# A change to a kernel

A Trainium2 kernel in raw Bass. Each change is traced through the code before it is run; then its result is given, and at the end why.

## The inputs

From the reference program:

~~~python
kernel_name = 'mk_gnn_preln_d2_gnn_r8_20d13c'
~~~

The reference program's inputs, by name, type and shape:

~~~text
x: float32 [1250, 512]
src: int32 [20000]
dst: int32 [20000]
L0_gnn_norm1_g: float32 [512]
L0_gnn_norm1_b: float32 [512]
L0_gnn_norm2_g: float32 [512]
L0_gnn_norm2_b: float32 [512]
L0_gnn_W_conv: float32 [512, 512]
L0_gnn_b_conv: float32 [512]
L0_gnn_Wq: float32 [512, 512]
L0_gnn_Wk: float32 [512, 512]
L0_gnn_Wv: float32 [512, 512]
L0_gnn_Wo: float32 [512, 512]
L0_gnn_proj: float32 [256, 64]
L1_gnn_eps: float32 []
L1_gnn_W1: float32 [512, 1024]
L1_gnn_b1: float32 [1024]
L1_gnn_g1: float32 [1024]
L1_gnn_be1: float32 [1024]
L1_gnn_W2: float32 [1024, 512]
L1_gnn_b2: float32 [512]
L1_gnn_g2: float32 [512]
L1_gnn_be2: float32 [512]
~~~

## The kernel

This version passes the check below. Parts that the changes do not touch are left out, as marked.

~~~python
from contextlib import ExitStack
import concourse.bass as bass
from concourse import mybir
F32 = mybir.dt.float32
F32R = mybir.dt.float32r
F16 = mybir.dt.float16
F8 = mybir.dt.float8e4
I32 = mybir.dt.int32
U8 = mybir.dt.uint8
ALU = mybir.AluOpType
ACT = mybir.ActivationFunctionType
AX = mybir.AxisListType
P = 128
KIB = 1024
N, D, HID, E = 1250, 512, 1024, 20000
# ... lines 16 to 18 left out
T = 10
L = N // T
FB = D // P
HB = HID // P
CH = 125
NCH = E // CH
G = 8
Q = 4
W = 50
NW = N // W
CODES = T * W
BIG = 16
COLS = [(0, 418), (418, 416), (834, 416)]
NC = len(COLS)
# ... lines 33 to 35 left out
assert all(d * WIN_MUL >> WIN_SHIFT == d // W and d * TILE_MUL >> TILE_SHIFT == d // L for d in range(N))
assert NCH == 160 and L * T == N and W * NW == N and CODES <= 512 and BIG * CH <= 2048
PARAMS = [("n1g", FB), ("n1b", FB), ("n2g", FB), ("n2b", FB), ("bc", FB),
          ("b1", HB), ("g1", HB), ("be1", HB), ("b2", FB), ("g2", FB), ("be2", FB)]
NPAR = sum(n for _, n in PARAMS)
PAR0 = {}
# ... lines 42 to 52 stand in the diff
        if c + 1 < NC:
            out += [("A", f, c + 1) for f in range(FB)]
        out += [("C", f, c) for f in range(FB)]
    return out
CONV = conv_order()
A1_FIRST = [(f, c) for f in (0, 1) for c in range(NC)]
A1_REST = [(f, c) for c in range(NC) for f in (2, 3)]
def plan_banks():
    place, used = {}, [0] * 8
    def take(name, bank):
        place[name] = (bank, used[bank])
        used[bank] += 1
# ... lines 65 to 77 stand in the diff
        take(f"B{f}{c}", n)
    for i in range(T):
        take(f"x{i}", 6)
        take(f"g{i}", 7)
    for n, (f, c) in enumerate(A1_REST):
        take(f"B{f}{c}", n)
    n = 6
    for b in range(HB):
        for c in range(NC):
            take(f"Z{b}{c}", n % 8)
# ... lines 88 to 96 left out
PLACE = plan_banks()
OUT_TILES = [(0, 4), (4, 8), (8, 10)]
class Own:
    def __init__(self, eng, sem):
        self.eng, self.sem, self.n = eng, sem, 0
    def mark(self, ins):
        self.n += 1
        ins.then_inc(self.sem, 1)
        return self.n
    def after(self, n):
        self.eng.wait_ge(self.sem, n)
    def step(self, ins):
        self.after(self.mark(ins))
def gnn_kernel(nc, x, src, dst, params, eps, w_conv, wq, wk, wv, wo, proj, w1, w2, out):
    with ExitStack() as ctx:
        sems = {}
        def sem(name):
            if name not in sems:
                sems[name] = ctx.enter_context(nc.semaphore(name))
            return sems[name]
        def place(name, shape, dt, kib):
            pad = nc.sbuf_tensor(name + "_at", [P, int(kib * KIB)], U8)
            pad.__enter__()
            it = nc.sbuf_tensor(name, shape, dt)
            t = it.__enter__()
            it.__exit__(None, None, None)
            pad.__exit__(None, None, None)
            return t
        iota_code = place("iota_code", [P, CODES], F16, 0.25)
        iota_lane = place("iota_lane", [P, P, G], F16, 1.25)
        ones16 = place("ones16", [P, P], F16, 3.25)
        zeros16 = place("zeros16", [P, CODES], F16, 3.5)
        ident = place("ident", [P, P], F32, 4.5)
        chunk_down = place("chunk_down", [NW, NCH], F32, 5)
        chunk_up = place("chunk_up", [NW, NCH], F32, 5.625)
        par = place("par", [P, NPAR], F32, 6.25)
        half2 = place("half2", [P, 2], F32, 6.5)
        minus_half = place("minus_half", [P, T], F32, 6.53125)
# ... lines 135 to 140 stand in the diff
        rng_f = place("rng_f", [1, 4, NW], F32, 7)
        red = place("red", [NW, 2], F32, 7.40625)
        wm = place("wm", [P, 2, 2], F32, 7.4375)
        st_row = place("st_row", [L, 2, 6], F32, 7.46875)
        att255 = place("att255", [P, FB], F32, 7.5625)
        st_f = place("st_f", [P, HB, NC, 6], F32, 86.25)
# ... lines 147 to 155 left out
        kmax1 = place("kmax1", [P, HEADS], F32, 87.4375)
        kmaxall = place("kmaxall", [P, HEADS], F32, 87.46875)
        nbk = place("nbk", [P, HEADS, 2], F32, 87.5)
        nbq = place("nbq", [P, HEADS, 2], F32, 87.5625)
# ... lines 160 to 166 stand in the diff
        hh = place("hh", [L, T, D], F16, 45)
        hl = place("hl", [L, T, D], F16, 55)
        hT = place("hT", [P, FB, N], F32, 65)
        S = place("S", [CH, P, NCH + G], F16, 88)
        ring = place("ring", [CH, G, CODES], F16, 130)
        tqk = place("tqk", [P, 2, FB, MAXN], F32, 138)
        sq = place("sq", [P, 2, FB, MAXN], F32, 146)
        wA = place("wA", [P, FB, D], F32, 154)
        wB = place("wB", [P, FB, D], F32, 162)
# ... lines 176 to 178 left out
        hring = place("hring", [L, 3, D], F32, 182.25)
# ... lines 180 to 191 left out
        slo = place("slo", [CH, NCH + G], F16, 206.4375)
# ... lines 193 to 197 left out
        rdb = place("rdb", [P, N], F32, 138)
        indb = place("indb", [P, N], F32, 143)
# ... lines 200 to 217 left out
        banks = [ctx.enter_context(nc.psum_tensor(f"bank{i}", [P, 512], F32)) for i in range(8)]
        full = [sem(f"full{i}") for i in range(8)]
        free = [sem(f"free{i}") for i in range(8)]
        def open_group(eng, name):
            bank, turn = PLACE[name]
            if turn:
                eng.wait_ge(free[bank], turn)
            return banks[bank]
        def close_group(ins, name):
            ins.then_inc(full[PLACE[name][0]], 1)
        def read_group(eng, name):
            bank, turn = PLACE[name]
            eng.wait_ge(full[bank], turn + 1)
            return banks[bank]
        def free_group(ins, name):
            ins.then_inc(free[PLACE[name][0]], 1)
# ... lines 234 to 238 left out
        def w_t(w):
            return w.rearrange("(k p) n -> p k n", p=P)
# ... lines 241 to 243 left out
        def _(sp):
            for a, d in enumerate((dst_t, src_t)):
                sp.dma_start(edge[:, a, 0, :], d[0:P, :]).then_inc(sem("d_edge"), 16)
            sp.wait_ge(sem("s_epad"), 1)
            for a, d in enumerate((dst_t, src_t)):
                sp.dma_start(edge[0:NCH - P, a, 1, :], d[P:NCH, :]).then_inc(sem("d_edge"), 16)
# ... lines 250 to 264 stand in the diff
            for half in range(2):
                sp.dma_start(x1[:, 5 * half:5 * half + 5, :],
                             x_t[5 * half:5 * half + 5].rearrange("t l d -> l t d")).then_inc(sem(f"d_x1{half}"), 16)
            sp.wait_ge(full[PLACE["C32"][0]], PLACE["C32"][1] + 1)
            sp.dma_start(w1_s[:], w_t(w1)[:, 0:2, :]).then_inc(sem("d_w1"), 16)
            sp.wait_ge(sem("s_w1"), 1)
            sp.dma_start(w1_s[:], w_t(w1)[:, 2:4, :]).then_inc(sem("d_w1"), 16)
            sp.wait_ge(sem("s_w1"), 2)
            sp.dma_start(w20_s[:], w_t(w2)[:, :, 0:P]).then_inc(sem("d_w20"), 16)
            sp.wait_ge(full[PLACE["Z72"][0]], PLACE["Z72"][1] + 1)
            sp.dma_start(w2_s[:], w_t(w2)[:, :, P:]).then_inc(sem("d_w2"), 16)
            for f in range(FB):
                sp.wait_ge(sem("s_out"), 3 * (f + 1))
                sp.dma_start(out_t[:, :, f * P:(f + 1) * P], x1[:, :, f * P:(f + 1) * P])\
                  .then_inc(sem("d_out"), 16)
            sp.wait_ge(sem("d_out"), 16 * FB)
        @block.gpsimd
        def _(pool):
# ... lines 283 to 298 left out
            pool.memset(code[:, NCH:], -1e6).then_inc(c, 1)
            pool.memset(slo[:, NCH:], -1.0).then_inc(c, 1)
            pool.memset(minus_half[:], -0.5).then_inc(c, 1)
            pool.memset(ones16[:], 1.0).then_inc(c, 1)
# ... lines 303 to 312 left out
            pool.dma_start(eps_col[:], eps.broadcast_to([P, 1])).then_inc(sem("d_par"), 16)
# ... lines 314 to 318 left out
            def row_scales(i, n, done):
# ... lines 320 to 322 left out
                pool.tensor_scalar(b, ln_tmp[:, 1, i:i + n], -1.0, None, ALU.mult).then_inc(done, 1)
# ... lines 324 to 329 left out
            def low_rows(i, rows, h_done, base):
                pool.wait_ge(sem(h_done), base + i + 1)
                pool.tensor_tensor(hl[:, i, :], rows[:, i % 3, :], hh[:, i, :], ALU.subtract)\
                    .then_inc(sem("s_hl"), 1)
            for pair in range(T // 2):
                pool.wait_ge(sem("s_mv"), pair + 1)
                row_scales(2 * pair, 2, sem("s_rs"))
                if pair:
                    low_rows(2 * pair - 2, hring, "s_hh", 0)
# ... lines 339 to 345 stand in the diff
                        pool.wait_ge(sem("s_kmax"), 1 + h0 // 4)
                        pool.partition_all_reduce(kmaxall[:, h0:h0 + 4], kmax1[:, h0:h0 + 4], P,
                                                  bass.bass_isa.ReduceOp.max).then_inc(sem("s_kall"), 1)
                        for h in range(h0, h0 + 4):
                            pool.wait_ge(free[PLACE[f"UK{h}"][0]], PLACE[f"UK{h}"][1] + 1)
                            pool.tensor_scalar(kf[:, h % 4], kf[:, h % 4], 1.0 / 16, KEPS, ALU.mult, ALU.add)\
                                .then_inc(sem("s_kf"), 1)
                    if name[:2] == "UQ":
                        h = int(name[2])
                        pool.wait_ge(free[PLACE[name][0]], PLACE[name][1] + 1)
# ... lines 356 to 360 left out
            pool.tensor_tensor(wc_lo[:], wA[:], wc_hi[:].bitcast(F32), ALU.subtract).then_inc(sem("s_wc"), 1)
# ... lines 362 to 417 left out
        def _(act):
            def copy(o, i, scale=1.0):
                return act.activation(o, i, ACT.Copy, scale=scale)
            def rows_T(i):
# ... lines 422 to 428 stand in the diff
                    act.wait_ge(sem("s_hl"), i - 2)
                    act.wait_ge(full[PLACE[f"hT{i - 3}"][0]], PLACE[f"hT{i - 3}"][1] + 1)
                act.activation(hring[:, i % 3, :], xring[:, i % 4, :], ACT.Relu,
# ... lines 432 to 443 stand in the diff
                elif name[0] == "V":
                    nt = int(name[1])
                    act.wait_ge(sem("s_vones"), 1)
                    ps = read_group(act, name)
                    free_group(copy(vaug[:, nt, :, 0:DH], ps[:].rearrange("p (h d) -> p h d", h=HEADS)), name)
                elif name in ("Q0", "Q1", "K0", "K1"):
                    a, f = "QK".index(name[0]), 2 * int(name[1])
                    ps = read_group(act, name)[:].rearrange("p (f n) -> p f n", f=2)
                    copy(tqk[:, a, f:f + 2, :], ps, SCALE).then_inc(sem("s_tqk"), 1)
                    free_group(act.activation(sq[:, a, f:f + 2, :], ps, ACT.Square, scale=SCALE), name)
                elif name in ("UK3", "UK7"):
                    h0 = 0 if name == "UK3" else 4
                    act.wait_ge(sem("s_nbk"), 1 + h0 // 4)
                    if h0:
                        act.wait_ge(full[PLACE["KV1"][0]], PLACE["KV1"][1] + 1)
# ... lines 459 to 465 left out
                elif name[:2] == "UQ":
                    h = int(name[2])
                    act.wait_ge(sem("s_nbq"), h + 1)
                    if h >= 2:
                        act.wait_ge(full[PLACE[f"QT{h - 2}"][0]], PLACE[f"QT{h - 2}"][1] + 1)
# ... lines 471 to 478 left out
                elif name[:2] == "QT":
                    h = int(name[2])
                    if h >= 2:
                        o = f"O{(h - 2) // 2}"
                        act.wait_ge(full[PLACE[o][0]], PLACE[o][1] + 1)
                    ps = read_group(act, name)
                    free_group(copy(qfT[:, h % 2], ps[:].rearrange("p (m n) -> p m n", m=2)), name)
                elif name[:2] == "AT":
                    nt = int(name[2])
# ... lines 488 to 508 stand in the diff
            n = 0
            for kind, f, ci in CONV:
                if kind == "A":
                    c0, w = COLS[ci]
                    act.wait_ge(sem("s_agf"), n + 1)
                    copy(agg_hi[:, f, c0:c0 + w], aggf[:, n % 4, 0:w]).then_inc(sem("s_agh"), 1)
# ... lines 515 to 526 left out
            for i in range(T):
                act.wait_ge(sem("s_rsb"), i + 1)
                if i >= 3:
                    act.wait_ge(sem("s_x1h"), i - 2)
                    act.wait_ge(full[7], PLACE[f"g{i - 3}"][1] + 1)
# ... lines 532 to 539 left out
            def high_agg1(order):
                nonlocal n
                for f, ci in order:
                    c0, w = COLS[ci]
                    act.wait_ge(sem("s_agf1"), n + 1)
                    copy(agg_hi[:, f, c0:c0 + w], aggf[:, n % 4, 0:w]).then_inc(sem("s_agh1"), 1)
                    n += 1
            high_agg1(A1_FIRST)
            for half in range(2):
                act.wait_ge(sem("d_w1"), 16 * (half + 1))
                copy(w1_hi[:, 2 * half:2 * half + 2, :], w1_s[:]).then_inc(sem("s_w1h"), 1)
# ... lines 551 to 562 left out
            for b in range(HB):
# ... lines 564 to 568 left out
                if b == 1:
                    act.wait_ge(sem("d_w20"), 16)
                    copy(w20_hi[:], w20_s[:]).then_inc(sem("s_w2h"), 1)
            z_norm(HB - 1)
            act.wait_ge(sem("d_w2"), 16)
            copy(w2_hi[:], w2_s[:]).then_inc(sem("s_w2h"), 1)
# ... lines 575 to 579 left out
            def u_norm(f):
                act.wait_ge(sem("s_bnu"), f + 1)
                if f >= 2:
                    act.wait_ge(full[PLACE[f"out{f - 2}2"][0]], PLACE[f"out{f - 2}2"][1] + 1)
# ... lines 584 to 593 left out
        def _(dve):
# ... lines 595 to 607 left out
            ps = read_group(dve, "codes")
            own.mark(dve.tensor_copy(code[:, 0:NCH], ps[0:CH, 0:NCH]))
            n_slo = dve.tensor_copy(slo[:, 0:NCH], ps[0:CH, NCH:2 * NCH])
            free_group(n_slo, "codes")
            ps = read_group(dve, "ranges")
            own.step(dve.tensor_scalar(sel[:, 0, :], ps[0:NW, 0:NCH], win_of_lane[:, 0:1], None, ALU.is_le))
            ins = dve.scalar_tensor_tensor(sel[:, 1, :], ps[0:NW, NCH:2 * NCH], win_of_lane[:, 0:1],
                                           sel[:, 0, :], ALU.is_ge, ALU.mult)
            free_group(ins, "ranges")
            dve.wait_ge(free[PLACE["ranges"][0]], PLACE["ranges"][1] + 1)
# ... lines 618 to 639 stand in the diff
            own.step(dve.tensor_scalar(rng_f[:, 1, :], rng_f[:, 0, :], float(NCH - 1), None, ALU.min))
            own.step(dve.scalar_tensor_tensor(rng_f[:, 2, :], rng_f[:, 1, :], 1.0, row[:, 1, :], ALU.add, ALU.max))
            own.mark(dve.tensor_copy(ranges[:, :, 0], rng_f[:, 1, :]))
            own.mark(dve.tensor_copy(ranges[:, :, 1], rng_f[:, 2, :]))
# ... lines 644 to 659 stand in the diff
                    free_group(dve.tensor_copy(diag[:], ps[:, 0:32].rearrange("p (a h n) -> p a h n", a=2, h=HEADS)), name)
                    dve.wait_ge(free[PLACE["DG"][0]], PLACE["DG"][1] + 1)
                elif name[:2] == "UK":
                    h = int(name[2])
                    ps = read_group(dve, name)
                    own.mark(dve.tensor_reduce(kmax[:, h, :], ps[:].rearrange("p (n m) -> p n m", n=2), AX.X, ALU.max))
                    if h % 4 == 3:
                        own.after(own.n)
                        own.step(dve.tensor_tensor(kmax1[:, h - 3:h + 1], kmax[:, h - 3:h + 1, 0],
                                                   kmax[:, h - 3:h + 1, 1], ALU.max))
                        dve.sem_inc(sem("s_kmax"), 1)
# ... lines 671 to 675 left out
                elif name[:2] == "UQ":
# ... lines 677 to 679 left out
                    dve.scalar_tensor_tensor(nbq[:, h, :], diag[:, 0, h, :], -1.0, qmax[:, h, :],
                                             ALU.mult, ALU.subtract).then_inc(sem("s_nbq"), 1)
                elif name[0] == "O":
                    g = int(name[1])
                    ps = read_group(dve, name)[:, 0:4 * (DH + 1)].rearrange("p (h n d) -> p h n d", h=2, n=2)
                    z = zden[:, :, :].rearrange("p a (h n) -> p a h n", h=2)
                    own.step(dve.tensor_scalar(z[:, 0], ps[:, :, :, DH], KEPS, None, ALU.add))
                    own.step(dve.reciprocal(z[:, 1], z[:, 0]))
                    for h in range(2):
                        o = attn[:, :, (2 * g + h) * DH:(2 * g + h + 1) * DH]
# ... lines 690 to 695 stand in the diff
                    if g == 0:
                        own.step(dve.tensor_scalar(neg_bc[:], pcol("bc", 0, FB), -1.0, None, ALU.mult))
                    own.step(dve.tensor_copy(att255[:, g:g + 2], ps[:, :, MAXN - 1]))
                    for f in (g, g + 1):
                        dve.scalar_tensor_tensor(hT[:, f, 0:MAXN], ps[:, f - g, :], pcol("bc", f),
                                                 hT[:, f, 0:MAXN], ALU.add, ALU.add)
                        ins = own.mark(dve.tensor_scalar(hT[:, f, MAXN:], hT[:, f, MAXN:], att255[:, f:f + 1],
# ... lines 703 to 708 stand in the diff
            lo_r, hi_r = dve.alloc_register("first_chunk"), dve.alloc_register("last_chunk")
# ... lines 710 to 720 stand in the diff
                            dve.reg_add(taken, taken, Q)
                            dve.wait_ge(sem("s_slot"), dve.snap(taken, min_val=Q, max_val=1 << 20))
                        ins = dve.tensor_scalar(ring[:, j, :], iota_code[0:CH], code[:, bass.ds(i + j, 1)],
                                                float(-CODES * t), ALU.subtract, ALU.is_equal)
                        if j % Q == Q - 1:
                            ins.then_inc(sem("s_hot"), 1)
                dve.reg_sub(span_r, hi_r, lo_r)
                with dve.If_lt(big_r, span_r):
                    dve.wait_ge(sem("s_at"), t + 1)
                    dve.tensor_tensor(ATlo[:, :, t * W:(t + 1) * W],
                                      banks[t % 2][0:L, 0:CODES].rearrange("p (a b) -> p a b", a=T),
                                      AT[:, :, t * W:(t + 1) * W], ALU.subtract, saturate=False)\
# ... lines 733 to 748 stand in the diff
                    own.after(own.n)
# ... lines 750 to 765 stand in the diff
                f, ci, k, mark = pend.pop(0)
                c0, w = COLS[ci]
                own.after(mark)
                if k >= 4:
                    dve.wait_ge(sem("s_agl"), k - 3)
                dve.scalar_tensor_tensor(aggf[:, k % 4, 0:w], indb[:, c0:c0 + w], bn_t[:, f:f + 1],
                                         tmpr[:, k % 2, 0:w], ALU.mult, ALU.add).then_inc(sem("s_agf"), 1)
            for kind, f, ci in CONV:
                c0, w = COLS[ci]
                name = f"{kind}{f}{ci}"
                if kind == "A":
# ... lines 777 to 779 left out
                    mark = own.mark(dve.scalar_tensor_tensor(tmpr[:, n % 2, 0:w], ps[:, 0:w], bn_s[:, f:f + 1],
# ... lines 781 to 784 left out
                    dve.sem_inc(free[PLACE[name][0]], 1)
                else:
# ... lines 787 to 790 left out
                    dve.wait_ge(free[PLACE[name][0]], PLACE[name][1] + 1)
# ... lines 792 to 796 left out
            dve.sem_inc(sem("s_mv2"), 1)
# ... lines 798 to 805 left out
            for i in range(T):
# ... lines 807 to 811 left out
                dve.wait_ge(free[6], PLACE[f"x{i}"][1] + 1)
# ... lines 813 to 815 left out
            for k, (f, ci) in enumerate(A1_FIRST + A1_REST):
                c0, w = COLS[ci]
                if k == 0:
                    dve.wait_ge(free[7], PLACE["g9"][1] + 1)
# ... lines 820 to 822 left out
                ins = dve.scalar_tensor_tensor(aggf[:, k % 4, 0:w], hT[:, f, c0:c0 + w], eps1[:, 0:1],
                                               ps[:, 0:w], ALU.mult, ALU.add).then_inc(sem("s_agf1"), 1)
                dve.wait_ge(sem("s_agf1"), k + 1)
                dve.sem_inc(free[PLACE[f"B{f}{ci}"][0]], 1)
            def z_stats(b, ci):
                c0, w = COLS[ci]
                bank, turn = PLACE[f"Z{b}{ci}"]
                dve.wait_ge(free[bank], turn + 1)
# ... lines 831 to 844 left out
            def out_add(f):
                for j, (t0, t1) in enumerate(OUT_TILES):
# ... lines 847 to 850 left out
                    dve.sem_inc(free[PLACE[f"out{f}{j}"][0]], 1)
                    dve.sem_inc(sem("s_out"), 1)
            for f in range(FB):
                for ci in range(NC):
                    c0, w = COLS[ci]
                    bank, turn = PLACE[f"U{f}{ci}"]
                    dve.wait_ge(free[bank], turn + 1)
# ... lines 858 to 864 left out
        def _(pe):
            def mm(o, l, r, start, stop):
                return pe.matmul(o, l, r, start=start, stop=stop, skip_group_check=True)
# ... lines 868 to 881 left out
            close_group(ins, "ranges")
            pe.wait_ge(sem("s_red"), 1)
            ps = open_group(pe, "rowranges")
            for a in range(2):
                ins = mm(ps[0:1, a * NW:(a + 1) * NW], red[:, a:a + 1], ident[0:NW, 0:NW], True, True)
            close_group(ins, "rowranges")
            def turn_rows(i, rows, h_done, name):
                pe.wait_ge(sem(h_done), i + 1)
                ps = open_group(pe, name)
# ... lines 891 to 903 stand in the diff
                    hT_ready[0] = True
                if name == "PT":
                    pe.wait_ge(sem("d_par"), 64)
                    ps = open_group(pe, name)
                    for a in range(2):
                        pe.transpose(ps[:, a * P:(a + 1) * P], proj_d[:, a, :], ident[:])
                    ins = pe.transpose(ps[:, M:M + NPAR], par_r[:], ident[0:NPAR, 0:NPAR])
                elif name[0] == "V":
                    nt = int(name[1])
                    pe.wait_ge(sem("d_wA"), 16)
                    ps = open_group(pe, name)
# ... lines 915 to 921 stand in the diff
                        f = 2 * int(name[1]) + j
# ... lines 923 to 928 stand in the diff
                    ps = open_group(pe, name)
                    for a in range(2):
                        for f in range(FB):
                            for n in range(2):
                                c = 16 * a + 4 * f + n
# ... lines 934 to 939 stand in the diff
                        ins = mm(ps[:, n * M:(n + 1) * M], tqk[p0:p0 + DH, a, h // 2, n * P:(n + 1) * P],
                                 projT[p0:p0 + DH, :], True, True)
                elif name[:2] == "KV":
                    g = int(name[2])
                    pe.wait_ge(sem("s_kf"), 2 * g + 2)
                    ps = open_group(pe, name)[:, 0:4 * (DH + 1)].rearrange("p (h m d) -> p h m d", h=2, m=2)
# ... lines 946 to 970 left out
                elif name[:2] == "AT":
# ... lines 972 to 974 left out
                    for f in range(FB):
                        ins = pe.transpose(ps[:, f * P:(f + 1) * P], attn[:, nt, f * P:(f + 1) * P], ident[:])
                elif name[:2] == "WO":
                    pe.wait_ge(sem("d_wB"), 32)
                    released("AT0")
                    released("AT1")
                    ps = open_group(pe, name)
                    for j in range(2):
                        f = 2 * int(name[2]) + j
                        for k in range(FB):
# ... lines 985 to 990 stand in the diff
            pe.reg_mov(big_r, BIG)
# ... lines 992 to 998 stand in the diff
                lo, hi = pe.snap(lo_r, min_val=0, max_val=NCH - 1), pe.snap(hi_r, min_val=1, max_val=NCH)
                if t >= 2:
                    pe.wait_ge(sem("s_at"), t - 1)
                    pe.wait_ge(sem("s_lo"), t - 1)
                ps = banks[t % 2]
                mm(ps[:, 0:CODES], ones16[0:CH, :], zeros16[0:CH, :], True, False)
                with pe.Fori(lo, hi, G) as i:
                    for j in range(G):
                        if j % Q == 0:
                            pe.reg_add(seen, seen, 1)
                            pe.wait_ge(sem("s_hot"), pe.snap(seen, min_val=1, max_val=1 << 20))
                        ins = mm(ps[:, 0:CODES], S[:, :, bass.ds(i + j, 1)].rearrange("e l c -> e (l c)"),
                                 ring[:, j, :], False, False)
                        if j % Q == Q - 1:
                            ins.then_inc(sem("s_slot"), Q)
# ... lines 1014 to 1044 stand in the diff
                n = 0
                for k in ks:
                    if order_wait:
                        order_wait(k)
                    for a, b in ((w_hi, x_hi), (w_hi, x_lo), (w_lo, x_hi)):
# ... lines 1050 to 1064 stand in the diff
                    ps = open_group(pe, name)
# ... lines 1066 to 1072 stand in the diff
                for f, ci in first:
                    c0, w = COLS[ci]
                    name = f"B{f}{ci}"
                    ps = open_group(pe, name) if k == 0 else banks[PLACE[name][0]]
                    fs = slice(f * P, (f + 1) * P)
                    mm(ps[:, 0:w], hh[:, k, fs], AT[:, k, c0:c0 + w], k == 0, False)
                    ins = mm(ps[:, 0:w], hl[:, k, fs], AT[:, k, c0:c0 + w], False, k == T - 1)
                    if k == T - 1:
                        close_group(ins, name)
            def agg1_extra():
                with pe.If_lt(big_r, most_r):
                    for f, ci in first:
                        c0, w = COLS[ci]
                        fs = slice(f * P, (f + 1) * P)
# ... lines 1087 to 1090 left out
            def agg1_extra_last():
                pe.wait_ge(sem("s_hl"), 2 * T)
                with pe.If_lt(big_r, most_r):
                    for f, ci in first:
                        c0, w = COLS[ci]
                        fs = slice(f * P, (f + 1) * P)
# ... lines 1097 to 1100 left out
            for i in range(T):
# ... lines 1102 to 1104 left out
                for f in range(FB):
                    ins = pe.transpose(ps[0:L, f * P:(f + 1) * P], hT[:, f, i * L:(i + 1) * L], ident[:])
                close_group(ins, f"x{i}")
                if i >= 1:
                    turn_rows(i - 1, hring1, "s_hb", f"g{i - 1}")
                if i >= 2:
                    agg1_rows(i - 2)
            turn_rows(T - 1, hring1, "s_hb", f"g{T - 1}")
            agg1_rows(T - 2)
# ... lines 1114 to 1127 stand in the diff
                    c0, w = COLS[ci]
                    if b == 0:
                        pe.wait_ge(sem("s_agl1"), len(A1_FIRST) + 2 * (ci + 1))
                    ps = open_group(pe, f"Z{b}{ci}")
                    bs = slice(b * P, (b + 1) * P)
                    ins = split3(ps, w, (lambda k: w1_hi[:, k, bs], lambda k: w1_lo[:, k, bs]),
                                 (lambda k: agg_hi[:, k, c0:c0 + w], lambda k: agg_lo[:, k, c0:c0 + w]), range(FB))
                    close_group(ins, f"Z{b}{ci}")
# ... lines 1136 to 1143 left out
            for f in range(FB):
                pe.wait_ge(sem("s_w2"), 1 if f == 0 else 2)
                for ci in range(NC):
# ... lines 1147 to 1150 left out
                    else:
                        fs = slice((f - 1) * P, f * P)
# ... lines 1153 to 1184 left out
~~~

## The check

Each version is built for the chip and then run in the instruction-level simulator with its race detector on. The run must end, and the outputs must be finite and agree with the reference within bounds. A version can fail by a data race, a semaphore race, a deadlock, NaN or inf, wrong values, a read of memory that it has not written, or a refusal by the build. The simulator fills memory that was never written with NaN and refuses most reads of bytes that still belong to an earlier tile.

## Change 1, to the kernel above

~~~diff
--- before.py
+++ after.py
@@ -42,11 +42,12 @@
 for _n, _k in PARAMS:
     PAR0[_n] = sum(k for _, k in PARAMS[:len(PAR0)])
 SLOTS = [s.split() for s in (
-    "PT V0", "V1 Q0", "Q1 K0", "K1", "DG UK0", "UK1 UK2", "UK3 UQ0", "UQ1", "KV0 KV1", "QT0 QT1", "UK4 UK5",
-    "UK6 UK7", "O0 UQ2", "UQ3 KV2", "KV3 QT2", "QT3 UQ4", "UQ5 O1", "QT4", "QT5 UQ6", "UQ7 O2", "QT6 QT7",
-    "O3", "AT0 AT1", "WO0 WO1", "")]
+    "hT0 hT1", "hT2 hT3", "hT4 hT5 PT", "hT6 hT7 V0", "hT8 hT9 V1", "K0 K1", "Q0", "Q1 UK0", "UK1 DG", "UK2 UK3",
+    "UQ0 UQ1", "KV0 KV1", "QT0 QT1 UK4", "UK5 UK6", "UK7 UQ2", "O0 UQ3", "KV2 KV3 QT2", "QT3 UQ4", "O1 UQ5",
+    "QT4 UQ6", "QT5 UQ7", "O2", "QT6 QT7 D0", "O3 D1", "AT0 AT1", "D2", "WO0 WO1", "")]
+STATS_AT = 6
 ATT = [name for slot in SLOTS for name in slot]
-assert len(SLOTS) == NW
+assert len(SLOTS) >= NW
 def conv_order():
     out = [("A", f, 0) for f in range(FB)]
     for c in range(NC):
@@ -65,13 +66,8 @@
     take("codes", 2)
     take("ranges", 3)
     take("rowranges", 4)
-    for i in range(T):
-        take(f"hT{i}", 4 + i % 4)
     for n, name in enumerate(ATT):
         take(name, 2 + n % 6)
-    take("deg", 6)
-    for j in range(6):
-        take(f"degb{j}", j)
     for n, (kind, f, c) in enumerate(CONV):
         take(f"{kind}{f}{c}", n % 8)
     for n, (f, c) in enumerate(A1_FIRST):
@@ -135,6 +131,8 @@
         win_of_lane = place("win_of_lane", [NW, 1], F32, 6.59375)
         eps1 = place("eps1", [P, 1], F32, 6.625)
         eps_col = place("eps_col", [P, 1], F32, 6.65625)
+        most_f = place("most_f", [1, 1], F32, 6.91015625)
+        lanes_mark = place("lanes_mark", [1, 1], F32, 6.9140625)
         ranges = place("ranges", [1, NW, 2], I32, 6.6875)
         most = place("most", [1, 1], I32, 6.90625)
         neg_bc = place("neg_bc", [P, FB], F32, 6.9375)
@@ -160,7 +158,6 @@
         qmax = place("qmax", [P, HEADS, 2], F32, 87.625)
         zden = place("zden", [P, 2, 4], F32, 87.6875)
         diag = place("diag", [P, 2, HEADS, 2], F32, 87.75)
-        deg2 = place("deg2", [L, 3, T], F32, 87.875)
         AT = place("AT", [L, T, N], F16, 8)
         ATlo_all = place("ATlo", [L, T * N], F8, 32.5)
         ATlo = ATlo_all[:].rearrange("p (t n) -> p t n", t=T)
@@ -250,15 +247,15 @@
             for i in range(4):
                 sp.dma_start(xring[:, i % 4, :], x_t[i]).then_inc(sem(f"d_x{i % 4}"), 16)
             sp.dma_start(wA[:], w_t(wv)).then_inc(sem("d_wA"), 16)
-            sp.dma_start(wB[:], w_t(wq)).then_inc(sem("d_wB"), 16)
+            sp.dma_start(wB[:], w_t(wk)).then_inc(sem("d_wB"), 16)
             for i in range(4, T):
                 sp.wait_ge(sem("s_hh"), i - 3)
                 sp.dma_start(xring[:, i % 4, :], x_t[i]).then_inc(sem(f"d_x{i % 4}"), 16)
             sp.wait_ge(full[PLACE["V1"][0]], PLACE["V1"][1] + 1)
-            sp.dma_start(wA[:], w_t(wk)).then_inc(sem("d_wA"), 16)
+            sp.dma_start(wA[:], w_t(wq)).then_inc(sem("d_wA"), 16)
+            sp.wait_ge(full[PLACE["K1"][0]], PLACE["K1"][1] + 1)
+            sp.dma_start(wB[:], w_t(wo)).then_inc(sem("d_wB"), 16)
             sp.wait_ge(full[PLACE["Q1"][0]], PLACE["Q1"][1] + 1)
-            sp.dma_start(wB[:], w_t(wo)).then_inc(sem("d_wB"), 16)
-            sp.wait_ge(full[PLACE["K1"][0]], PLACE["K1"][1] + 1)
             sp.dma_start(wA[:], w_t(w_conv)).then_inc(sem("d_wA"), 16)
             sp.wait_ge(full[PLACE["WO1"][0]], PLACE["WO1"][1] + 1)
             sp.wait_ge(sem("s_wc"), 1)
@@ -339,7 +336,7 @@
                     low_rows(2 * pair - 1, hring, "s_hh", 0)
             low_rows(T - 2, hring, "s_hh", 0)
             low_rows(T - 1, hring, "s_hh", 0)
-            for slot in range(NW + 1):
+            for slot in range(len(SLOTS) + 1):
                 for name in (SLOTS[slot - 1] if slot else []):
                     if name in ("UK3", "UK7"):
                         h0 = 0 if name == "UK3" else 4
@@ -422,7 +419,7 @@
                 ps = read_group(act, f"hT{i}")
                 free_group(copy(hT[:, :, i * L:(i + 1) * L],
                                 ps[:, 0:FB * L].rearrange("p (f l) -> p f l", f=FB)), f"hT{i}")
-            for i in range(T):
+            def rows(i):
                 act.wait_ge(sem(f"d_x{i % 4}"), 16 * (i // 4 + 1))
                 act.wait_ge(sem("s_rs"), i // 2 + 1)
                 if i >= 3:
@@ -432,12 +429,11 @@
                                bias=ln_b[:, i:i + 1], scale=ln_s[:, i:i + 1]).then_inc(sem("s_h"), 1)
                 act.activation(hh[:, i, :], xring[:, i % 4, :], ACT.Relu,
                                bias=ln_b[:, i:i + 1], scale=ln_s[:, i:i + 1]).then_inc(sem("s_hh"), 1)
-                if i:
-                    rows_T(i - 1)
-            rows_T(T - 1)
             SCALE = float(DH) ** -0.25
             def attention(name):
-                if name == "PT":
+                if name[:2] == "hT":
+                    rows_T(int(name[2]))
+                elif name == "PT":
                     ps = read_group(act, name)
                     copy(projT[:], ps[:, 0:M])
                     free_group(copy(par[:], ps[:, M:M + NPAR]), name)
@@ -488,21 +484,16 @@
                     ps = read_group(act, name)
                     free_group(copy(attnT[:, :, nt * P:(nt + 1) * P],
                                     ps[:].rearrange("p (f n) -> p f n", f=FB)), name)
-            for t in range(NW):
-                act.wait_ge(sem("s_win"), t + 1)
-                copy(AT[:, :, t * W:(t + 1) * W],
-                     banks[t % 2][0:L, 0:CODES].rearrange("p (a b) -> p a b", a=T)).then_inc(sem("s_at"), 1)
+            for t in range(len(SLOTS)):
+                for name in SLOTS[t]:
+                    if name[:2] == "hT":
+                        rows(int(name[2]))
+                if t < NW:
+                    act.wait_ge(sem("s_win"), t + 1)
+                    copy(AT[:, :, t * W:(t + 1) * W],
+                         banks[t % 2][0:L, 0:CODES].rearrange("p (a b) -> p a b", a=T)).then_inc(sem("s_at"), 1)
                 for name in (SLOTS[t - 1] if t else []):
                     attention(name)
-            for name in SLOTS[NW - 1]:
-                attention(name)
-            for j in range(6):
-                if j == 0:
-                    act.wait_ge(full[PLACE["UQ7"][0]], PLACE["UQ7"][1] + 1)
-                t0 = 4 * (j % 3)
-                w = min(4, T - t0) * L
-                ps = read_group(act, f"degb{j}")
-                free_group(copy((rdb, indb)[j // 3][:, t0 * L:t0 * L + w], ps[:, 0:w]), f"degb{j}")
             act.wait_ge(sem("d_wA"), 48)
             act.wait_ge(full[PLACE["O3"][0]], PLACE["O3"][1] + 1)
             copy(wc_hi[:], wA[:]).then_inc(sem("s_wch"), 1)
@@ -618,22 +609,14 @@
             own.step(dve.tensor_tensor(sel[:, 0, :], sel[:, 1, :], chunk_down[:], ALU.mult))
             own.step(dve.tensor_tensor(sel[:, 1, :], sel[:, 1, :], chunk_up[:], ALU.mult))
             dve.tensor_reduce(red[:], sel[:], AX.X, ALU.max).then_inc(sem("s_red"), 1)
-            def lanes(g):
-                if g == 0:
-                    dve.wait_ge(free[PLACE["codes"][0]], PLACE["codes"][1] + 1)
-                a = slo[:, g * G:(g + 1) * G]
-                a = bass.AP(tensor=a.tensor, offset=a.offset, ap=[list(a.ap[0]), [0, P], [1, G]])
-                return dve.tensor_tensor(S[:, :, g * G:(g + 1) * G], iota_lane[0:CH], a, ALU.is_equal)
             def row_stats(i):
                 dve.wait_ge(sem(f"d_x{i % 4}"), 16 * (i // 4 + 1))
                 own.step(dve.bn_stats(st_row[:, i % 2, :], xring[:, i % 4, :]))
                 ins = dve.bn_aggr(mv_row[:, i, :], st_row[:, i % 2, :])
                 if i % 2:
                     ins.then_inc(sem("s_mv"), 1)
-            g = 0
-            row_stats(0)
-            row_stats(1)
-            lanes(0)
+            for i in range(4):
+                row_stats(i)
             ps = read_group(dve, "rowranges")
             row = ps[0:1, 0:2 * NW].rearrange("p (a t) -> p a t", a=2)
             own.step(dve.tensor_scalar(rng_f[:, 0, :], row[:, 0, :], -1.0, float(NCH), ALU.mult, ALU.add))
@@ -644,16 +627,7 @@
             own.step(dve.tensor_tensor(rng_f[:, 3, :], rng_f[:, 2, :], rng_f[:, 1, :], ALU.subtract))
             ins = dve.tensor_reduce(most[:], rng_f[:, 3, :], AX.X, ALU.max)
             free_group(ins, "rowranges")
-            g = 1
-            for i in range(2, T):
-                row_stats(i)
-                for _ in range(2):
-                    lanes(g)
-                    g += 1
-            while g < (NCH + G) // G:
-                ins = lanes(g)
-                g += 1
-            ins.then_inc(sem("s_S"), 1)
+            own.step(dve.tensor_reduce(most_f[:], rng_f[:, 3, :], AX.X, ALU.max))
             def attention(name):
                 if name == "DG":
                     ps = read_group(dve, name)
@@ -690,6 +664,15 @@
                         zz = zden[:, 1, 2 * h:2 * h + 2].unsqueeze(2).broadcast_to([P, 2, DH])
                         ins = dve.tensor_tensor(o, ps[:, h, :, 0:DH], zz, ALU.mult)
                     free_group(ins, name)
+                elif name[0] == "D":
+                    c0, w = COLS[int(name[1])]
+                    if name == "D0":
+                        dve.wait_ge(full[PLACE["UQ7"][0]], PLACE["UQ7"][1] + 1)
+                    ps = read_group(dve, name)
+                    own.mark(dve.tensor_scalar(indb[:, c0:c0 + w], ps[:, 0:w], 1.0, None, ALU.min))
+                    own.step(dve.tensor_scalar(rdb[:, c0:c0 + w], ps[:, 0:w], 1.0, None, ALU.max))
+                    n_deg[0] = own.mark(dve.reciprocal(rdb[:, c0:c0 + w], rdb[:, c0:c0 + w]))
+                    dve.sem_inc(free[PLACE[name][0]], 1)
                 elif name[:2] == "WO":
                     g = 2 * int(name[2])
                     ps = read_group(dve, name)[:].rearrange("p (f n) -> p f n", f=2)
@@ -703,6 +686,7 @@
                                                    pcol("bc", f), ALU.add, ALU.add))
                     own.after(own.n)
                     dve.sem_inc(free[PLACE[name][0]], 1)
+            n_deg = [0]
             def feature_stats(f, ci, ap, stat_block=None):
                 return dve.bn_stats(st_f[:, stat_block if stat_block is not None else f, ci, :], ap)
             taken = dve.alloc_register("taken")
@@ -710,11 +694,30 @@
             span_r, big_r = dve.alloc_register("chunks_spanned"), dve.alloc_register("exact_chunks")
             dve.reg_mov(big_r, BIG)
             dve.reg_mov(taken, 0)
+            built, groups = dve.alloc_register("lanes_built"), dve.alloc_register("lane_groups")
+            need_r = dve.alloc_register("lanes_needed")
+            dve.reg_mov(built, 0)
+            dve.reg_mov(groups, 0)
+            dve.wait_ge(free[PLACE["codes"][0]], PLACE["codes"][1] + 1)
             dve.wait_ge(free[PLACE["rowranges"][0]], PLACE["rowranges"][1] + 1)
             dve.wait_ge(sem("s_atlo0"), 1)
             for t in range(NW):
                 dve.load([lo_r, hi_r], ranges[0:1, t, :])
                 lo, hi = dve.snap(lo_r, min_val=0, max_val=NCH - 1), dve.snap(hi_r, min_val=1, max_val=NCH)
+                dve.reg_add(need_r, hi_r, G - 1)
+                with dve.If_lt(built, need_r):
+                    with dve.Fori(dve.snap(built, min_val=0, max_val=NCH), dve.snap(need_r, min_val=G, max_val=NCH + G - 1),
+                                  G) as c:
+                        c = nc.s_assert_within(c, 0, NCH, skip_runtime_bounds_check_because=
+                                               "a multiple of G below NCH + G - 1, and G divides NCH")
+                        a = slo[:, bass.ds(c, G)].unsqueeze(1).broadcast_to([CH, P, G])
+                        dve.tensor_tensor(S[:, :, bass.ds(c, G)], iota_lane[0:CH], a, ALU.is_equal)\
+                           .then_inc(sem("s_S"), 1)
+                        dve.reg_add(built, built, G)
+                        dve.reg_add(groups, groups, 1)
+                        dve.wait_ge(sem("s_S"), dve.snap(groups, min_val=1, max_val=NCH))
+                        dve.tensor_scalar(lanes_mark[:], most_f[:], 1.0, None, ALU.mult)
+                dve.end_ifs()
                 with dve.Fori(lo, hi, G) as i:
                     for j in range(G):
                         if j % Q == 0:
@@ -733,16 +736,17 @@
                        .then_inc(sem("s_lo"), 1)
                 with dve.Else():
                     dve.sem_inc(sem("s_lo"), 1)
-                if 3 <= t < 3 + FB * NC:
-                    f, ci = divmod(t - 3, NC)
-                    if t == 3:
-                        dve.wait_ge(free[PLACE["hT9"][0]], PLACE["hT9"][1] + 1)
-                        dve.wait_ge(free[PLACE["hT8"][0]], PLACE["hT8"][1] + 1)
-                        dve.wait_ge(free[PLACE["hT7"][0]], PLACE["hT7"][1] + 1)
-                        dve.wait_ge(free[PLACE["hT6"][0]], PLACE["hT6"][1] + 1)
+                for i in (4 + 2 * t, 5 + 2 * t):
+                    if i < T:
+                        row_stats(i)
+                if STATS_AT <= t < STATS_AT + FB * NC:
+                    f, ci = divmod(t - STATS_AT, NC)
+                    if t == STATS_AT:
+                        for i in range(T):
+                            dve.wait_ge(free[PLACE[f"hT{i}"][0]], PLACE[f"hT{i}"][1] + 1)
                     c0, w = COLS[ci]
                     own.mark(feature_stats(f, ci, hT[:, f, c0:c0 + w]))
-                if t == 3 + FB * NC:
+                if t == STATS_AT + FB * NC:
                     own.after(own.n)
                     for f in range(FB):
                         own.mark(dve.bn_aggr(mv_f[:, f, :], st_f[:, f].rearrange("p c s -> p (c s)")))
@@ -750,16 +754,11 @@
                     dve.sem_inc(sem("s_mv1"), 1)
                 for name in (SLOTS[t - 1] if t else []):
                     attention(name)
-            for name in SLOTS[NW - 1]:
-                attention(name)
-            ps = read_group(dve, "deg")
-            own.mark(dve.tensor_scalar(deg2[:, 1, :], ps[0:L, 0:T], 1.0, None, ALU.min))
-            own.step(dve.tensor_scalar(deg2[:, 2, :], ps[0:L, 0:T], 1.0, None, ALU.max))
-            ins = dve.reciprocal(deg2[:, 0, :], deg2[:, 2, :])
-            free_group(ins, "deg")
+            for slot in SLOTS[NW - 1:]:
+                for name in slot:
+                    attention(name)
             dve.wait_ge(sem("s_bn1"), 1)
-            for j in range(6):
-                dve.wait_ge(free[PLACE[f"degb{j}"][0]], PLACE[f"degb{j}"][1] + 1)
+            own.after(n_deg[0])
             pend = []
             n = 0
             def finish_agg():
@@ -891,13 +890,14 @@
                 for f in range(FB):
                     ins = pe.transpose(ps[:, f * L:(f + 1) * L], rows[:, i % 3, f * P:(f + 1) * P], ident[0:L, 0:L])
                 close_group(ins, name)
-            for i in range(T):
-                turn_rows(i, hring, "s_h", f"hT{i}")
             hT_ready = [False]
             def released(name):
                 bank, turn = PLACE[name]
                 pe.wait_ge(free[bank], turn + 1)
             def attention(name):
+                if name[:2] == "hT":
+                    turn_rows(int(name[2]), hring, "s_h", name)
+                    return
                 if name[0] in "VQK" and name[:2] not in ("KV", "QT") and not hT_ready[0]:
                     for i in range(3):
                         released(f"hT{i}")
@@ -915,7 +915,7 @@
                     for k in range(FB):
                         ins = mm(ps[:], hT[:, k, nt * P:(nt + 1) * P], wA[:, k, :], k == 0, k == FB - 1)
                 elif name in ("Q0", "Q1", "K0", "K1"):
-                    w, d, n = (wB, "d_wB", 16) if name[0] == "Q" else (wA, "d_wA", 32)
+                    w, d, n = (wA, "d_wA", 32) if name[0] == "Q" else (wB, "d_wB", 16)
                     pe.wait_ge(sem(d), n)
                     ps = open_group(pe, name)
                     for j in range(2):
@@ -923,6 +923,14 @@
                         for k in range(FB):
                             ins = mm(ps[:, j * MAXN:(j + 1) * MAXN], w[:, k, f * P:(f + 1) * P], hT[:, k, 0:MAXN],
                                      k == 0, k == FB - 1)
+                elif name[0] == "D" and name != "DG":
+                    c0, w = COLS[int(name[1])]
+                    windows = -(-(c0 + w) // W)
+                    pe.wait_ge(sem("s_at"), windows)
+                    pe.wait_ge(sem("s_lo"), windows)
+                    ps = open_group(pe, name)
+                    ins = accumulate([(ps[:, 0:w], [(ones16[0:L, :], AT[:, k, c0:c0 + w]) for k in range(T)],
+                                       [(ones16[0:L, :], ATlo[:, k, c0:c0 + w]) for k in range(T)])])[0]
                 elif name == "DG":
                     for q in ("Q0", "Q1", "K0", "K1"):
                         released(q)
@@ -934,6 +942,7 @@
                                 ins = mm(ps[:, c:c + 3:2], sq[:, a, f, n * P:(n + 1) * P], half2[:], True, True)
                 elif name[:2] in ("UQ", "UK"):
                     a, h = "QK".index(name[1]), int(name[2])
+                    released(f"{name[1]}{h // 4}")
                     ps = open_group(pe, name)
                     p0 = DH * (h % 2)
                     for n in range(2):
@@ -985,6 +994,20 @@
                             ins = mm(ps[:, j * MAXN:(j + 1) * MAXN], wB[:, k, f * P:(f + 1) * P], attnT[:, k, :],
                                      k == 0, k == FB - 1)
                 close_group(ins, name)
+            def accumulate(groups):
+                for ps, pairs, _ in groups:
+                    mm(ps, *pairs[0], True, False)
+                with pe.If_lt(big_r, most_r):
+                    for ps, _, extra in groups:
+                        for l, r in extra:
+                            mm(ps, l, r, False, False)
+                pe.end_ifs()
+                last = []
+                for ps, pairs, _ in groups:
+                    for n, (l, r) in enumerate(pairs[1:]):
+                        ins = mm(ps, l, r, False, n == len(pairs) - 2)
+                    last.append(ins)
+                return last
             seen = pe.alloc_register("seen")
             lo_r, hi_r = pe.alloc_register("first_chunk_pe"), pe.alloc_register("last_chunk_pe")
             most_r, big_r = pe.alloc_register("most_chunks"), pe.alloc_register("exact_chunks_pe")
@@ -992,7 +1015,6 @@
             pe.reg_mov(seen, 0)
             pe.wait_ge(free[PLACE["rowranges"][0]], PLACE["rowranges"][1] + 1)
             pe.load([most_r], most[0:1, 0:1])
-            pe.wait_ge(sem("s_S"), 1)
             pe.sem_inc(sem("s_slot"), G)
             for t in range(NW):
                 pe.load([lo_r, hi_r], ranges[0:1, t, :])
@@ -1014,31 +1036,11 @@
                 mm(ps[:, 0:1], ones16[0:CH, :], zeros16[0:CH, 0:1], False, True).then_inc(sem("s_win"), 1)
                 for name in SLOTS[t]:
                     attention(name)
+            for slot in SLOTS[NW:]:
+                for name in slot:
+                    attention(name)
             pe.wait_ge(sem("s_at"), NW)
             pe.wait_ge(sem("s_lo"), NW)
-            def accumulate(ps, pairs, extra, finish):
-                mm(ps, *pairs[0], True, False)
-                with pe.If_lt(big_r, most_r):
-                    for l, r in extra:
-                        mm(ps, l, r, False, False)
-                pe.end_ifs() if finish else None
-                for n, (l, r) in enumerate(pairs[1:]):
-                    ins = mm(ps, l, r, False, n == len(pairs) - 2)
-                return ins
-            ps = open_group(pe, "deg")
-            for i in range(T):
-                cols = slice(i * L, (i + 1) * L)
-                ins = accumulate(ps[0:L, i:i + 1], [(AT[:, k, cols], ones16[0:L, 0:1]) for k in range(T)],
-                                 [(ATlo[:, k, cols], ones16[0:L, 0:1]) for k in range(T)], True)
-            close_group(ins, "deg")
-            released("deg")
-            for j in range(6):
-                ps = open_group(pe, f"degb{j}")
-                t0 = 4 * (j % 3)
-                for i in range(t0, min(t0 + 4, T)):
-                    ins = mm(ps[:, (i - t0) * L:(i - t0 + 1) * L],
-                             deg2[:, j // 3, i:i + 1].broadcast_to([L, P]), ident[0:L, 0:L], True, True)
-                close_group(ins, f"degb{j}")
             pe.wait_ge(sem("s_hl"), T)
             def split3(ps, w, wts, acts, ks, order_wait=None):
                 (w_hi, w_lo), (x_hi, x_lo) = wts, acts
@@ -1050,15 +1052,22 @@
                         ins = mm(ps[:, 0:w], a(k), b(k), n == 0, n == 3 * len(ks) - 1)
                         n += 1
                 return ins
+            def aggregate(kind, blocks, ci):
+                c0, w = COLS[ci]
+                groups = []
+                for f in blocks:
+                    ps, fs = open_group(pe, f"{kind}{f}{ci}"), slice(f * P, (f + 1) * P)
+                    groups.append((ps[:, 0:w],
+                                   [(h[:, k, fs], AT[:, k, c0:c0 + w]) for k in range(T) for h in (hh, hl)],
+                                   [(h[:, k, fs], ATlo[:, k, c0:c0 + w]) for k in range(T) for h in (hh, hl)]))
+                for f, ins in zip(blocks, accumulate(groups)):
+                    close_group(ins, f"{kind}{f}{ci}")
             for kind, f, ci in CONV:
                 c0, w = COLS[ci]
                 name = f"{kind}{f}{ci}"
                 if kind == "A":
-                    ps = open_group(pe, name)
-                    fs = slice(f * P, (f + 1) * P)
-                    ins = accumulate(ps[:, 0:w],
-                                     [(h[:, k, fs], AT[:, k, c0:c0 + w]) for k in range(T) for h in (hh, hl)],
-                                     [(h[:, k, fs], ATlo[:, k, c0:c0 + w]) for k in range(T) for h in (hh, hl)], True)
+                    if f == 0:
+                        aggregate("A", range(FB), ci)
                 else:
                     pe.wait_ge(sem("s_wc"), 1)
                     pe.wait_ge(sem("s_agl"), FB * (ci + 1))
@@ -1066,7 +1075,7 @@
                     fs = slice(f * P, (f + 1) * P)
                     ins = split3(ps, w, (lambda k: wc_hi[:, k, fs], lambda k: wc_lo[:, k, fs]),
                                  (lambda k: agg_hi[:, k, c0:c0 + w], lambda k: agg_lo[:, k, c0:c0 + w]), range(FB))
-                close_group(ins, name)
+                    close_group(ins, name)
             first = A1_FIRST
             def agg1_rows(k):
                 pe.wait_ge(sem("s_hl"), T + k + 1)
@@ -1114,14 +1123,8 @@
             agg1_extra()
             agg1_extra_last()
             agg1_rows(T - 1)
-            for f, ci in A1_REST:
-                c0, w = COLS[ci]
-                ps = open_group(pe, f"B{f}{ci}")
-                fs = slice(f * P, (f + 1) * P)
-                ins = accumulate(ps[:, 0:w],
-                                 [(h[:, k, fs], AT[:, k, c0:c0 + w]) for k in range(T) for h in (hh, hl)],
-                                 [(h[:, k, fs], ATlo[:, k, c0:c0 + w]) for k in range(T) for h in (hh, hl)], True)
-                close_group(ins, f"B{f}{ci}")
+            for ci in range(NC):
+                aggregate("B", (2, 3), ci)
             pe.wait_ge(sem("s_w1"), 2)
             for b in range(HB):
                 for ci in range(NC):
~~~

### Trace

1. Hunks in order.
 - SLOTS: now 28 slots, with hT0..hT9 and D0..D2; STATS_AT=6.
 - plan_banks: hT, deg and degb lose separate places; all ATT names take banks 2..7.
 - SBUF: adds `most_f` and `lanes_mark`, drops `deg2`.
 - SP: wk goes to wB, wq to wA; the two reload waits swap.
 - Pool: slot range follows len(SLOTS).
 - ACT: `rows(i)` per slot, hT branch, loop over all slots, degb copies gone.
 - DVE: `lanes` moves into the window loop under `built`/`need_r`; s_S is counted; row stats for 4..9 move into the loop; D branch writes indb/rdb; tail waits change.
 - PE: hT and D branches, `released` before UK/UQ, s_S wait gone, grouped `accumulate`, `aggregate` for A and B.

2. Banks. Numbering ATT gives hT0..hT5 banks 2..7, PT 2, hT6 3, hT7 4, V0 5, hT8 6, hT9 7, V1 2, K0 3, K1 4, Q0 5, Q1 6, UK0 7, UK1 2, DG 3, UK2 4, UK3 5, UQ0 6, UQ1 7. ACT holds UK0..UK3 until UK3. Their banks 7,2,4,5 are distinct, with DG on 3. UQ1 (slot 10) wants bank 7 after UK3 (slot 9). The second set has UK4 6, UK5 7, UK6 2, UK7 3, UQ2 4, O0 5, UQ3 6. UQ3 is slot 15 and UK7 slot 14. Every reuse falls in a later slot.

3. Can PE wait on its own slot? ACT handles SLOTS[t-1] after `s_win >= t+1`, and PE issues slot t after window t, so a dependence on slot t-1 is legal. V0 (3) needs hT2 (1); UK0 (7) needs K0 (5); DG (8) needs Q1 (7); QT0 (12) needs UQ0 (10); QT6/QT7 (22) need UQ6/UQ7 (19, 20); O1 (18) needs QT3 (17); O3 (23) needs QT7 (22); AT0 (24) needs O3 (23); WO0 (26) needs AT1 (24). None needs its own slot. ACT's backward waits: UQ6 needs full QT4, both slot 19, but PE has issued both before ACT reaches them. QT4 needs full O1 (18); UK7 needs full KV1 (11). No cycle.

4. Row pipeline. DVE runs stats 0..3 first, then 4,5 at t=0, 6,7 at t=1, 8,9 at t=2. ACT at t=0 does rows 0,1. At t=1, row 3 waits s_hl>=1 (Pool pair 1, s_mv 2, available) and full hT0 (PE slot 0). At t=2, row 5 waits full hT2 (PE slot 1) and s_hl>=3, which Pool pair 2 gives from stats at t=0. At t=4, row 9 waits s_hl>=7 (pair 4, stats at t=2) and full hT6 (slot 3). DVE stats 9 needs x9, so s_hh>=6, which is ACT row 5 at t=2, itself dependent on no PE slot after slot 1. It turns without deadlock. The xring reload waits s_hh, which follows s_rs and hence the stats that read the old slot.

5. Weights. V0 and V1 read wA at d_wA 16; wq enters wA after full V1 and Q waits `"d_wA", 32`. K reads wB at 16; wo enters after full K1 and WO waits 32. w_conv enters wA after full Q1 and makes 48, ACT's wait. The skill's TensorE page states that matmuls complete in program order, so one full count covers earlier readers.

6. UK before DG: has tqk landed? Formerly DG released all four. Now `released(f"{name[1]}{h // 4}")` waits the Square following the tqk copy; K0 holds blocks 0,1, heads 0..3. projT: V1 on bank 2 opened after PT was freed. DVE sees DG (slot 8) before UK3 (slot 9), so diag exists for nbk.

7. S. Does PE read lanes that nobody built? The consumer loop reads up to hi-1+7 = hi+6. The builder runs c from built while c < hi+7, in steps of 8. With hi=1: need 8, c=0. With hi=9 and built 8: need 16, c=8. With hi=160: need 167, c reaches 160, writing 160..167 of 168. Inside the If, built<=160, matching the snap and the assert. groups ends at 21. built never falls, so an unordered hi is safe also.
 PE lost `wait_ge(s_S, 1)`. DVE now waits s_S to reach groups before issuing ring writes, and PE waits their s_hot: S is complete transitively. slo is guarded by the free wait on codes before the loop. The operands of the tensor_tensor are SBUF fp16 with a dim-0 partition step; both inputs start at partition 0.

8. Small tensors. most ends at byte 7076; most_f is 7076..7080, lanes_mark 7080..7084, neg_bc 7104. Would allocator rounding to 32 bytes put both at 7104? Every old address is a multiple of 32, so that is possible. Then lanes_mark = most_f*1 rewrites the same value, each rewrite follows an s_S wait, and neg_bc is first written at WO0 after the loop. Values survive either way. most_f itself is written under own.step before any use.

9. D groups. D0 needs windows ceil(418/50)=9, D1 ceil(834/50)=17, D2 25. They sit in slots 22, 23 and 25, where s_at and s_lo can have reached 9, 17, 25; D2 follows the last window. Shapes: ones16[0:125,:] against AT[125,418] gives [128,418] in one bank, every partition holding the degree, which is what rdb and indb need. `accumulate` is bound before the first call; ATlo is zeroed by s_atlo0 where unwritten. The DVE branch tests "DG" first; PE excludes it explicitly.
 On DVE, own.step after the second PSUM read covers both reads, then reciprocal runs in place, then free is raised. own.after(n_deg[0]) precedes consumers.

10. What do rdb and indb overwrite? rdb is 138..142.9 and indb 143..147.9, over tqk and the head of sq. DVE waits full UQ7, the last tqk reader; DG read sq earlier in PE order. ring ends below 138 (8000 bytes). AT, O3 and WO now run after some of these writes; the places of attn, attnT, qf and vaug are in omitted lines. Likewise whether xring shares bytes with anything PT or V0 writes cannot be seen.

11. Stats. At t=6 DVE waits free of all ten hT; ACT did hT9 at t=5. Groups run t=6..17, aggregation at 18, before WO modifies hT at slot 26. The last slots are walked by all engines: ACT 24..26 in the extended loop, DVE from 24 in `SLOTS[NW - 1:]`, PE from 25 in `SLOTS[NW:]`.

12. Aggregates. CONV banks are A*0 0..3, A*1 4..7, C*0 0..3, A*2 4..7. Opening four at once for A*2 waits DVE's frees of A*1, for which PE work is already issued. Banks 0,1 have turn 0, but `wait_ge(s_at, NW)` and s_lo stand in front. B2c/B3c follow A1_REST order, two banks at a time, after the A1_FIRST banks are freed. Separate banks keep each start flag from clearing another group's bits, as the skill's PSUM page requires.

13. Weighing. No fault was met in printed lines. The riskiest new access is PE's read of S without its own wait, closed by `dve.wait_ge(sem("s_S"), dve.snap(groups, ...))` ahead of s_hot. What remains is hidden overlap around 138..148 KiB or xring, and builder handling of a loop inside an If. The forecast is a pass.

Verdict before the run: it passes the check (chance of passing: 76 in 100).

### Result

The version read memory that it had not written, or went out of bounds.

~~~text
RuntimeError: Attempt to read data for sbuf tensor most_f (id: 33) accessed memory that's potentially conflicting with
  - lanes_mark (line 117, 
~~~

## Trying a fix

Step 8 met the shared address of most_f (id: 33) and lanes_mark; the read that the message refuses is likely the repeated lanes_mark update. After "(line 117, " it is cut. Each needs its own 32-byte unit; deg2's vacated bytes hold both and also spare neg_bc.

~~~diff
--- before.py
+++ after.py
@@ -132,6 +132,6 @@
         eps1 = place("eps1", [P, 1], F32, 6.625)
         eps_col = place("eps_col", [P, 1], F32, 6.65625)
-        most_f = place("most_f", [1, 1], F32, 6.91015625)
-        lanes_mark = place("lanes_mark", [1, 1], F32, 6.9140625)
+        most_f = place("most_f", [1, 1], F32, 87.875)
+        lanes_mark = place("lanes_mark", [1, 1], F32, 87.90625)
         ranges = place("ranges", [1, NW, 2], I32, 6.6875)
         most = place("most", [1, 1], I32, 6.90625)
~~~

Bytes 89984 and 90016 are multiples of 32. diag ends at 89984 and S starts at 90112, so both tensors fit in the 128 bytes that deg2 left. Writing lanes_mark then no longer touches most_f or neg_bc. A left-out tensor on deg2's bytes is unlikely. The larger risk is a later fault hidden so far, such as rdb and indb over left-out tensors; a pass remains more likely. Chance of passing: 76 in 100.

The patched version passed the check.

The pass confirms that separate bytes for `most_f` and `lanes_mark` clear the refusal, and that no left-out tensor clashes at the new address under this check. It does not test which trip was refused, and the patched version was not run on a chip. The patch cures the fault for the check and gives up no overlap and no part of the change. Byte 7136, behind `neg_bc`, would hold one of the two by the printed lines.

## Why change 1 failed

The deciding rule is the stated check: most reads are refused when their bytes were last written through another tensor, whatever value they hold. `place` lets a tensor start behind its pad, so an address off the allocation step moves up to the next multiple. The step of 32 bytes is inferred from the printed addresses, not printed itself. Before the change, the printed small tensors all sat on such multiples.

By the code a chip should take no harm (not run): the copy repeats the value, no printed line reads `lanes_mark`, and `neg_bc` is written later on the same engine.

On a chip. Only the checker objects to this; by the code and the pages no harm to the result on a chip follows (not run).

The trace in hindsight. Step 8 went wrong. It computed 7076, 7080 and 7104, asked whether rounding would "put both at 7104", and closed with "Values survive either way." That answers a question about values. The check also refuses most reads of bytes that belong to another tensor, whatever they hold.

Running the builder by hand for a second trip would have shown it. Step 7 did run that loop to 21 groups, but did not take the `lanes_mark` line through it.

Step 13 then wrote "No fault was met in printed lines" and put the remaining risk around 138 to 148 KiB or `xring`, and on the builder's loop, though the open alias was in step 8. The patched version passed without a change at any of those places.

The bank, slot, lane and window counts in steps 2 to 4, 7, 9, 11 and 12 hold.

To carry over. When a change adds hand-placed small tensors, convert each address to bytes, test it against the 32-byte step that its neighbours keep, and treat a read of one tensor after another has written the same bytes as refused under this check, even if the values agree.
